# First full raw-Bass version of the DLRM tower: embedding gathers, two CIN layers by pair products split into three field groups, and a pipelined three-layer MLP over four chunks

A Trainium2 kernel in raw Bass, reviewed for correctness before it was run.

## The reference

~~~python
import numpy as np
import jax
import jax.numpy as jnp
def _softmax(x, axis=-1):
    return jax.nn.softmax(x, axis=axis)
def _gelu(x):
    return jax.nn.gelu(x, approximate=True)
def _silu(x):
    return jax.nn.silu(x)
def _sigmoid(x):
    return jax.nn.sigmoid(x)
def _layernorm(x, axis=-1, eps=1e-05):
    m = jnp.mean(x, axis=axis, keepdims=True)
    v = jnp.var(x, axis=axis, keepdims=True)
    return (x - m) / jnp.sqrt(v + eps)
def _scatter_add(tgt, idx, src, axis=0):
    return tgt.at[idx].add(src)
def _segment_sum(src, seg, n):
    return jax.ops.segment_sum(src, seg, n)
kernel_name = 'mk_dlrm_tower_d1_rec_r8_939ece'
def setup_inputs(seed: int=0):
    np.random.seed(seed)
    _w = jnp.asarray
    def _rec_inputs():
        import jax
        import jax.numpy as jnp
        _tk = jax.random.key(seed)
        dense_ctx = jax.random.normal(jax.random.fold_in(_tk, 190), (512, 16), jnp.float32)
        ids = jnp.stack([jax.random.randint(jax.random.fold_in(_tk, 200 + f), (512,), 0, v, jnp.int32) for f, v in enumerate([1000, 125000, 12500, 125000, 1250, 125000, 12500, 1250, 125000, 1000, 125000, 12500, 1000, 125000, 1250, 1000, 125000, 12500, 1000, 12500, 1000, 1000, 1250, 1000, 1000, 1000])], axis=1)
        tbl_0 = 0.05 * jax.random.normal(jax.random.fold_in(_tk, 500 + 0), (1000, 32), jnp.float32)
        tbl_1 = 0.05 * jax.random.normal(jax.random.fold_in(_tk, 500 + 1), (125000, 32), jnp.float32)
        tbl_2 = 0.05 * jax.random.normal(jax.random.fold_in(_tk, 500 + 2), (12500, 32), jnp.float32)
        tbl_3 = 0.05 * jax.random.normal(jax.random.fold_in(_tk, 500 + 3), (125000, 32), jnp.float32)
        tbl_4 = 0.05 * jax.random.normal(jax.random.fold_in(_tk, 500 + 4), (1250, 32), jnp.float32)
        tbl_5 = 0.05 * jax.random.normal(jax.random.fold_in(_tk, 500 + 5), (125000, 32), jnp.float32)
        tbl_6 = 0.05 * jax.random.normal(jax.random.fold_in(_tk, 500 + 6), (12500, 32), jnp.float32)
        tbl_7 = 0.05 * jax.random.normal(jax.random.fold_in(_tk, 500 + 7), (1250, 32), jnp.float32)
        tbl_8 = 0.05 * jax.random.normal(jax.random.fold_in(_tk, 500 + 8), (125000, 32), jnp.float32)
        tbl_9 = 0.05 * jax.random.normal(jax.random.fold_in(_tk, 500 + 9), (1000, 32), jnp.float32)
        tbl_10 = 0.05 * jax.random.normal(jax.random.fold_in(_tk, 500 + 10), (125000, 32), jnp.float32)
        tbl_11 = 0.05 * jax.random.normal(jax.random.fold_in(_tk, 500 + 11), (12500, 32), jnp.float32)
        tbl_12 = 0.05 * jax.random.normal(jax.random.fold_in(_tk, 500 + 12), (1000, 32), jnp.float32)
        tbl_13 = 0.05 * jax.random.normal(jax.random.fold_in(_tk, 500 + 13), (125000, 32), jnp.float32)
        tbl_14 = 0.05 * jax.random.normal(jax.random.fold_in(_tk, 500 + 14), (1250, 32), jnp.float32)
        tbl_15 = 0.05 * jax.random.normal(jax.random.fold_in(_tk, 500 + 15), (1000, 32), jnp.float32)
        tbl_16 = 0.05 * jax.random.normal(jax.random.fold_in(_tk, 500 + 16), (125000, 32), jnp.float32)
        tbl_17 = 0.05 * jax.random.normal(jax.random.fold_in(_tk, 500 + 17), (12500, 32), jnp.float32)
        tbl_18 = 0.05 * jax.random.normal(jax.random.fold_in(_tk, 500 + 18), (1000, 32), jnp.float32)
        tbl_19 = 0.05 * jax.random.normal(jax.random.fold_in(_tk, 500 + 19), (12500, 32), jnp.float32)
        tbl_20 = 0.05 * jax.random.normal(jax.random.fold_in(_tk, 500 + 20), (1000, 32), jnp.float32)
        tbl_21 = 0.05 * jax.random.normal(jax.random.fold_in(_tk, 500 + 21), (1000, 32), jnp.float32)
        tbl_22 = 0.05 * jax.random.normal(jax.random.fold_in(_tk, 500 + 22), (1250, 32), jnp.float32)
        tbl_23 = 0.05 * jax.random.normal(jax.random.fold_in(_tk, 500 + 23), (1000, 32), jnp.float32)
        tbl_24 = 0.05 * jax.random.normal(jax.random.fold_in(_tk, 500 + 24), (1000, 32), jnp.float32)
        tbl_25 = 0.05 * jax.random.normal(jax.random.fold_in(_tk, 500 + 25), (1000, 32), jnp.float32)
        _rk = jax.random.fold_in(_tk, 7)
        W_top1 = 0.0606339 * jax.random.normal(jax.random.fold_in(_tk, 801), (272, 512), jnp.float32)
        W_top2 = 0.0441942 * jax.random.normal(jax.random.fold_in(_tk, 802), (512, 256), jnp.float32)
        W_top3 = 0.0625 * jax.random.normal(jax.random.fold_in(_tk, 803), (256, 1), jnp.float32)
        b_top1 = jnp.zeros((512,), jnp.float32)
        b_top2 = jnp.zeros((256,), jnp.float32)
        return (dense_ctx, ids, tbl_0, tbl_1, tbl_2, tbl_3, tbl_4, tbl_5, tbl_6, tbl_7, tbl_8, tbl_9, tbl_10, tbl_11, tbl_12, tbl_13, tbl_14, tbl_15, tbl_16, tbl_17, tbl_18, tbl_19, tbl_20, tbl_21, tbl_22, tbl_23, tbl_24, tbl_25, W_top1, b_top1, W_top2, b_top2, W_top3)
    dense_ctx, ids, tbl_0, tbl_1, tbl_2, tbl_3, tbl_4, tbl_5, tbl_6, tbl_7, tbl_8, tbl_9, tbl_10, tbl_11, tbl_12, tbl_13, tbl_14, tbl_15, tbl_16, tbl_17, tbl_18, tbl_19, tbl_20, tbl_21, tbl_22, tbl_23, tbl_24, tbl_25, W_top1, b_top1, W_top2, b_top2, W_top3 = _rec_inputs()
    def _L0_rec_setup():
        import jax, jax.numpy as jnp
        import numpy as np
        M_FIELDS = 26
        H1 = 128
        H2 = 128
        BATCH = 256
        EMB_K = 32
        def _cin_layer(x_prev, x0, W, b):
            return jnp.einsum('bik,bjk,hij->bhk', x_prev, x0, W) + b[None, :, None]
        key = jax.random.key(seed)
        k0, k1, k2, k3, k4 = jax.random.split(key, 5)
        inputs = jax.random.normal(k0, (BATCH, M_FIELDS, EMB_K), dtype=jnp.float32)
        W1 = jax.random.normal(k1, (H1, M_FIELDS, M_FIELDS), dtype=jnp.float32) * 0.05
        b1 = jax.random.normal(k2, (H1,), dtype=jnp.float32) * 0.05
        W2 = jax.random.normal(k3, (H2, H1, M_FIELDS), dtype=jnp.float32) * 0.05
        b2 = jax.random.normal(k4, (H2,), dtype=jnp.float32) * 0.05
        return {'inputs': inputs, 'W1': W1, 'b1': b1, 'W2': W2, 'b2': b2}
    _L0_rec_all = _L0_rec_setup()
    _L0_rec_in = {k: v for k, v in _L0_rec_all.items() if k in ('W1', 'b1', 'W2', 'b2')}
    del _L0_rec_all
    return {'dense_ctx': dense_ctx, 'ids': ids, 'tbl_0': tbl_0, 'tbl_1': tbl_1, 'tbl_2': tbl_2, 'tbl_3': tbl_3, 'tbl_4': tbl_4, 'tbl_5': tbl_5, 'tbl_6': tbl_6, 'tbl_7': tbl_7, 'tbl_8': tbl_8, 'tbl_9': tbl_9, 'tbl_10': tbl_10, 'tbl_11': tbl_11, 'tbl_12': tbl_12, 'tbl_13': tbl_13, 'tbl_14': tbl_14, 'tbl_15': tbl_15, 'tbl_16': tbl_16, 'tbl_17': tbl_17, 'tbl_18': tbl_18, 'tbl_19': tbl_19, 'tbl_20': tbl_20, 'tbl_21': tbl_21, 'tbl_22': tbl_22, 'tbl_23': tbl_23, 'tbl_24': tbl_24, 'tbl_25': tbl_25, 'W_top1': W_top1, 'b_top1': b_top1, 'W_top2': W_top2, 'b_top2': b_top2, 'W_top3': W_top3, 'L0_rec_W1': _L0_rec_in['W1'], 'L0_rec_b1': _L0_rec_in['b1'], 'L0_rec_W2': _L0_rec_in['W2'], 'L0_rec_b2': _L0_rec_in['b2']}
def reference(dense_ctx, ids, tbl_0, tbl_1, tbl_2, tbl_3, tbl_4, tbl_5, tbl_6, tbl_7, tbl_8, tbl_9, tbl_10, tbl_11, tbl_12, tbl_13, tbl_14, tbl_15, tbl_16, tbl_17, tbl_18, tbl_19, tbl_20, tbl_21, tbl_22, tbl_23, tbl_24, tbl_25, W_top1, b_top1, W_top2, b_top2, W_top3, L0_rec_W1, L0_rec_b1, L0_rec_W2, L0_rec_b2):
    import jax
    import jax.numpy as jnp
    def _L0_rec_ref(inputs, W1, b1, W2, b2):
        import jax, jax.numpy as jnp
        import numpy as np
        M_FIELDS = 26
        H1 = 128
        H2 = 128
        BATCH = 256
        EMB_K = 32
        def _cin_layer(x_prev, x0, W, b):
            return jnp.einsum('bik,bjk,hij->bhk', x_prev, x0, W) + b[None, :, None]
        x1 = _cin_layer(inputs, inputs, W1, b1)
        x2 = _cin_layer(x1, inputs, W2, b2)
        res = jnp.concatenate([x1, x2], axis=1)
        return jnp.sum(res, axis=-1)
    e = jnp.stack([tbl_0[ids[:, 0]], tbl_1[ids[:, 1]], tbl_2[ids[:, 2]], tbl_3[ids[:, 3]], tbl_4[ids[:, 4]], tbl_5[ids[:, 5]], tbl_6[ids[:, 6]], tbl_7[ids[:, 7]], tbl_8[ids[:, 8]], tbl_9[ids[:, 9]], tbl_10[ids[:, 10]], tbl_11[ids[:, 11]], tbl_12[ids[:, 12]], tbl_13[ids[:, 13]], tbl_14[ids[:, 14]], tbl_15[ids[:, 15]], tbl_16[ids[:, 16]], tbl_17[ids[:, 17]], tbl_18[ids[:, 18]], tbl_19[ids[:, 19]], tbl_20[ids[:, 20]], tbl_21[ids[:, 21]], tbl_22[ids[:, 22]], tbl_23[ids[:, 23]], tbl_24[ids[:, 24]], tbl_25[ids[:, 25]]], axis=1)
    z = _L0_rec_ref(e, L0_rec_W1, L0_rec_b1, L0_rec_W2, L0_rec_b2)
    z = z.reshape(z.shape[0], -1)
    h = jnp.concatenate([z, dense_ctx], axis=1)
    h = jnp.maximum(h @ W_top1 + b_top1, 0.0)
    h = jnp.maximum(h @ W_top2 + b_top2, 0.0)
    y = h @ W_top3
    return y
_drawn_inputs = setup_inputs
def setup_inputs(seed=0):
    import zlib
    import numpy as np
    out = dict(_drawn_inputs(seed))
    spreads = {'b_top1': (0.0, 0.8), 'b_top2': (0.0, 0.8)}
    factors = {'tbl_0': 8.0,
     'tbl_1': 8.0,
     'tbl_2': 8.0,
     'tbl_3': 8.0,
     'tbl_4': 8.0,
     'tbl_5': 8.0,
     'tbl_6': 8.0,
     'tbl_7': 8.0,
     'tbl_8': 8.0,
     'tbl_9': 8.0,
     'tbl_10': 8.0,
     'tbl_11': 8.0,
     'tbl_12': 8.0,
     'tbl_13': 8.0,
     'tbl_14': 8.0,
     'tbl_15': 8.0,
     'tbl_16': 8.0,
     'tbl_17': 8.0,
     'tbl_18': 8.0,
     'tbl_19': 8.0,
     'tbl_20': 8.0,
     'tbl_21': 7.69,
     'tbl_22': 8.0,
     'tbl_23': 8.0,
     'tbl_24': 8.0,
     'tbl_25': 8.0,
     'L0_rec_W1': 7.893,
     'L0_rec_W2': 3.924,
     'dense_ctx': 5.185}
    for name, (base, spread) in spreads.items():
        noise = np.random.default_rng([zlib.crc32(name.encode()), seed]).standard_normal(out[name].shape)
        drawn = base * np.exp(spread * noise) if base else spread * noise
        out[name] = jnp.asarray(drawn.astype(out[name].dtype))
    for name, factor in factors.items():
        out[name] = (out[name] * factor).astype(out[name].dtype)
    return out
~~~

## The kernel

A first version; none has passed the check yet.

The kernel evaluates both CIN layers after summing over k, so it needs only products of two fields and their sums against a third. The fields are split into groups D, E and F. Same-group pairs go through a 127-row table and E×F pairs plus singles through a 99-row table, and the weights of the remaining cross pairs are folded into those rows once at the start. Four chunks of 128 samples then run through Pool gathers, DVE transposes and products, PE contractions and ACT evacuation. The MLP of one chunk overlaps the contractions of the next.

~~~python
import concourse.bass as bass
from concourse import mybir
from concourse.alu_op_type import AluOpType as ALU
from contextlib import ExitStack
FIELDS, K, BATCH, HID = 26, 32, 512, 128
CHUNK = 128
CHUNKS = BATCH // CHUNK
QUADS = 4
GROUPS = CHUNK // QUADS
STARTS, SIZES = (0, 8, 17), (8, 9, 9)
D, E, F = 0, 1, 2
PARTS = (E, F, D)
ND, NE, NF = SIZES
TRI = [n * (n + 1) // 2 for n in SIZES]
ROWS_AT = (0, TRI[0], TRI[0] + TRI[1])
ONE = sum(TRI)
NY = ONE + 1
NEF = NE * NF
NX = NEF + NE + NF
CY = FIELDS + 1
CX = ND + 1
PCOLS = NY + NX
CROSS = 225
RCOLS = NY + CROSS
YB, XB = 4, 8
U1, U2 = 512, 256
def shift_row(part, s):
    return ROWS_AT[part] + sum(SIZES[part] - t for t in range(s))
def tower_kernel(nc, dense_t, ids, tables, w_top1, b_top1, w_top2, b_top2, w_top3, w1, b1, w2t, b2, out):
    f32, i32 = mybir.dt.float32, mybir.dt.int32
    ACT = mybir.ActivationFunctionType
    assert NY <= 128 and NX <= 128 and NEF + ND * (NE + NF) == CROSS == NE * (ND + NF) + NF * ND
    with ExitStack() as ctx:
        def sb(name, shape, dt=f32):
            return ctx.enter_context(nc.sbuf_tensor(name, shape, dt))
        def sem(name):
            return ctx.enter_context(nc.semaphore(name))
        def view(t, offset, dims, at=0, parts=128):
            row = 1
            for n in t.shape[1:]:
                row *= n
            return bass.AP(t, at * row + offset, [[row, parts]] + [list(d) for d in dims])
        ids_all = sb("ids_all", [128, CHUNKS, FIELDS], i32)
        ids_now = sb("ids_now", [128, FIELDS], i32)
        rows = sb("rows", [128, FIELDS, K])
        emb = sb("emb", [128, GROUPS, FIELDS])
        blk = sb("blk", [128, GROUPS, QUADS, CY])
        prod = sb("prod", [128, GROUPS, PCOLS])
        t_y = sb("t_y", [NY, CY, CHUNK])
        t_x = sb("t_x", [NX, CX, CHUNK])
        w1_raw = sb("w1_raw", [128, FIELDS, FIELDS])
        wq = sb("wq", [128, FIELDS, FIELDS])
        w2 = sb("w2", [128, FIELDS, HID])
        wq_y = sb("wq_y", [128, NY])
        wq_cross = sb("wq_cross", [128, 3, CROSS])
        wq_x = sb("wq_x", [128, CX, NX])
        r = sb("r", [128, FIELDS, RCOLS])
        v_y = sb("v_y", [NY, FIELDS, HID])
        v_x = sb("v_x", [NEF, ND, HID])
        u_y = sb("u_y", [NY, HID])
        u_x = sb("u_x", [NX, CX, HID])
        ident = sb("ident", [128, 128])
        b2_col = sb("b2_col", [128, 1])
        kb2 = sb("kb2", [128, 1])
        z = sb("z", [128, 2, CHUNK])
        dense = sb("dense", [16, BATCH])
        wt1 = sb("wt1", [128, 2, U1])
        wt1d = sb("wt1d", [16, U1])
        bt1 = sb("bt1", [128, U1 // 128])
        wt2 = sb("wt2", [128, U1 // 128, U2])
        bt2 = sb("bt2", [128, U2 // 128])
        wt3 = sb("wt3", [128, U2 // 128])
        h1 = sb("h1", [128, U1 // 128, CHUNK])
        h2 = sb("h2", [128, U2 // 128, CHUNK])
        y = sb("y", [1, BATCH])
        bank = [ctx.enter_context(nc.psum_tensor(f"bank{n}", [128, 512], f32)) for n in range(8)]
        ps_y, ps_x = bank[0:2], bank[2:4]
        ps_z = bank[4:6]
        ps_h1, ps_h2 = bank[6], bank[7]
        ps_out = ps_h2[:, U2:U2 + CHUNK]
        ids_loaded, w1_loaded, w2_loaded, b1_loaded = sem("ids_loaded"), sem("w1_loaded"), sem("w2_loaded"), sem("b1_loaded")
        mlp_loaded, b2_loaded = sem("mlp_loaded"), sem("b2_loaded")
        ids_copied = sem("ids_copied")
        rows_in = [sem(f"rows_in{p}") for p in range(3)]
        rows_used = [sem(f"rows_used{p}") for p in range(3)]
        blk_copied = sem("blk_copied")
        presets = sem("presets")
        ident_ready = sem("ident_ready")
        dve_done = sem("dve_done")
        wq_ready = sem("wq_ready")
        cross_mm, cross_out = sem("cross_mm"), sem("cross_out")
        cross_added = sem("cross_added")
        turned, turned_out = sem("turned"), sem("turned_out")
        kb2_ready = sem("kb2_ready")
        prod_ready = sem("prod_ready")
        y_mm, x_mm = sem("y_mm"), sem("x_mm")
        y_out, x_out = sem("y_out"), sem("x_out")
        z2_mm, z1_mm, z2_out, z1_out = sem("z2_mm"), sem("z1_mm"), sem("z2_out"), sem("z1_out")
        h1_mm, h1_out, h2_mm, h2_out = sem("h1_mm"), sem("h1_out"), sem("h2_mm"), sem("h2_out")
        out_mm, out_out, stored = sem("out_mm"), sem("out_out"), sem("stored")
        NYB, NXB = GROUPS // YB, GROUPS // XB
        TURN_U = [("uy", 0, 1)] + [("ux", n, min(4, CX - n)) for n in range(0, CX, 4)]
        TURN_V = [("vx", n, 4) for n in range(0, ND, 4)] + [("vy", n, min(4, FIELDS - n)) for n in range(0, FIELDS, 4)]
        U1T, U2T = U1 // 128, U2 // 128
        CROSS_BANKS = 6
        block = ctx.enter_context(nc.Block())
        @block.sync
        def _(sp):
            sp.dma_start(ids_all[:, :, :], ids.rearrange("(c p) f -> p c f", p=CHUNK)).then_inc(ids_loaded, 16)
            sp.dma_start(w1_raw[:, :, :], w1).then_inc(w1_loaded, 16)
            half = FIELDS // 2
            sp.dma_start(w2[:, 0:half, :], w2t[:, 0:half, :]).then_inc(w2_loaded, 16)
            sp.dma_start(w2[:, half:, :], w2t[:, half:, :]).then_inc(w2_loaded, 16)
            sp.dma_start(wt1[:, :, :], w_top1[0:2 * HID, :].rearrange("(t p) n -> p t n", p=128)).then_inc(mlp_loaded, 16)
            sp.dma_start(wt1d[:, :], w_top1[2 * HID:, :]).then_inc(mlp_loaded, 16)
            sp.dma_start(dense[:, :], dense_t).then_inc(mlp_loaded, 16)
            sp.dma_start(wt2[:, :, :], w_top2.rearrange("(t p) n -> p t n", p=128)).then_inc(mlp_loaded, 16)
            sp.dma_start(bt1[:, :], b_top1).then_inc(mlp_loaded, 16)
            sp.dma_start(bt2[:, :], b_top2).then_inc(mlp_loaded, 16)
            sp.dma_start(wt3[:, :], w_top3).then_inc(mlp_loaded, 16)
            sp.wait_ge(out_out, CHUNKS)
            sp.dma_start(out, y[:, :]).then_inc(stored, 16)
            sp.wait_ge(stored, 16)
        MLP_LOADS = 7 * 16
        @block.gpsimd
        def _(pool):
            pool.memset(ident[:, :], 0.0).then_inc(ident_ready, 1)
            pool.wait_ge(ident_ready, 1)
            pool.affine_select(out=ident[:, :], in_=ident[:, :], compare_op=ALU.not_equal, fill=1.0, base=0,
                               pattern=[[-1, 128]], channel_multiplier=1).then_inc(ident_ready, 1)
            pool.wait_ge(ids_loaded, 16)
            def gather(c, first):
                for n, p in enumerate(PARTS):
                    at, size = STARTS[p], SIZES[p]
                    if not first:
                        pool.wait_ge(rows_used[p], c)
                    pool.tensor_copy(ids_now[:, at:at + size], ids_all[:, c, at:at + size]).then_inc(ids_copied, 1)
                    pool.wait_ge(ids_copied, 3 * c + n + 1)
                    pool.nop(nofuse=True)
                    for f in range(at, at + size):
                        pool.indirect_dma_start(
                            rows[:, f, :], None, tables[f],
                            bass.IndirectOffsetOnAxis(ap=ids_now[:, f:f + 1], axis=0)).then_inc(rows_in[p], 16)
            gather(0, True)
            with pool.Fori(1, CHUNKS) as c:
                gather(c, False)
        def diagonal(part, s):
            return view(wq, STARTS[part] * (FIELDS + 1) + s, [(FIELDS + 1, SIZES[part] - s)])
        @block.vector
        def _(dve):
            steps = [0]
            def settle(instruction):
                steps[0] += 1
                instruction.then_inc(dve_done, 1)
                dve.wait_ge(dve_done, steps[0])
            dve.memset(wq_x[:, :, :], 0.0)
            settle(dve.memset(blk[:, :, :, :], 0.0))
            for q in range(QUADS):
                dve.memset(blk[32 * q:32 * q + 32, :, q, 0:1], 1.0)
            dve.memset(prod[:, :, ONE:ONE + 1], 1.0).then_inc(presets, 1)
            dve.wait_ge(w1_loaded, 16)
            settle(dve.tensor_tensor(wq[:, :, :], w1_raw[:, :, :], w1_raw[:, :, :].rearrange("p a b -> p b a"), ALU.add))
            settle(dve.tensor_copy(view(wq, 0, [(FIELDS + 1, FIELDS)]), view(w1_raw, 0, [(FIELDS + 1, FIELDS)])))
            d0, e0, f0 = STARTS
            for p in range(3):
                for s in range(SIZES[p]):
                    at = shift_row(p, s)
                    dve.tensor_copy(wq_y[:, at:at + SIZES[p] - s], diagonal(p, s))
            def block_of(out_t, offset, a0, na, c0, nc_):
                step = nc_
                if isinstance(offset, tuple):
                    offset, step = offset
                return dve.tensor_copy(view(out_t, offset, [(step, na), (1, nc_)]), wq[:, a0:a0 + na, c0:c0 + nc_])
            block_of(wq_cross, 0, e0, NE, f0, NF)
            block_of(wq_cross, NEF, d0, ND, e0, NE + NF)
            block_of(wq_cross, (CROSS, ND + NF), e0, NE, d0, ND)
            block_of(wq_cross, (CROSS + ND, ND + NF), e0, NE, f0, NF)
            block_of(wq_cross, CROSS + NE * (ND + NF), f0, NF, d0, ND)
            block_of(wq_cross, 2 * CROSS, f0, NF, d0, ND + NE)
            block_of(wq_cross, 2 * CROSS + NF * (ND + NE), e0, NE, d0, ND).then_inc(wq_ready, 1)
            block_of(wq_x, 0, e0, NE, f0, NF)
            dve.tensor_copy(view(wq_x, NX + NEF, [(NX, ND), (1, NE + NF)]),
                            wq[:, e0:, 0:ND].rearrange("p i j -> p j i")).then_inc(wq_ready, 1)
            def products(c, first):
                for p in PARTS:
                    at, size = STARTS[p], SIZES[p]
                    dve.wait_ge(rows_in[p], 16 * size * (c + 1))
                    if not first:
                        dve.wait_ge(blk_copied, 3 * c)
                    dve.transpose(emb[:, :, at:at + size].rearrange("p g f -> p f g"),
                                  rows[:, at:at + size, :]).then_inc(rows_used[p], 1)
                    dve.wait_ge(rows_used[p], c + 1)
                    if p == PARTS[0] and not first:
                        dve.wait_ge(x_mm, NXB * c)
                    for s in range(size):
                        row = shift_row(p, s)
                        last = dve.tensor_tensor(prod[:, :, row:row + size - s], emb[:, :, at:at + size - s],
                                                 emb[:, :, at + s:at + size], ALU.mult)
                    if p == F:
                        one_f = [(FIELDS, GROUPS), (0, NE), (1, NF)]
                        e_one = [(FIELDS, GROUPS), (1, NE), (0, NF)]
                        dve.tensor_tensor(view(prod, NY, [(PCOLS, GROUPS), (NF, NE), (1, NF)]),
                                          view(emb, e0, e_one), view(emb, f0, one_f), ALU.mult)
                        dve.tensor_copy(prod[:, :, NY + NEF:], emb[:, :, e0:])
                last.then_inc(prod_ready, 1)
            products(0, True)
            dve.wait_ge(cross_out, FIELDS)
            other, single = NY, NY + NEF
            wide = ND + NE
            def add_cross(which):
                for s in range(which, ND):
                    rows_at = shift_row(D, s)
                    dst = view(r, e0 * RCOLS + rows_at, [(1, ND - s), (RCOLS, NE + NF)])
                    src = single + ((s * RCOLS) if which == 0 else s * (NE + NF))
                    dve.tensor_tensor(dst, dst, view(r, src, [(RCOLS + NE + NF, ND - s), (1, NE + NF)]), ALU.add)
                for p, o in ((E, F), (F, E)):
                    for s in range(which, SIZES[p]):
                        rows_at = shift_row(p, s)
                        src = STARTS[p] * RCOLS + other + ((s * RCOLS) if which == 0 else s * wide)
                        for c0, n, slot in ((0, ND, 0), (STARTS[o], SIZES[o], ND)):
                            dst = view(r, c0 * RCOLS + rows_at, [(1, SIZES[p] - s), (RCOLS, n)])
                            dve.tensor_tensor(dst, dst, view(r, src + slot, [(RCOLS + wide, SIZES[p] - s), (1, n)]), ALU.add)
                dst = view(r, NY, [(NF, NE), (1, NF), (RCOLS, ND)])
                tail = NY + NE * wide
                if which == 0:
                    src = view(r, f0 * RCOLS + tail, [(ND, NE), (RCOLS, NF), (1, ND)])
                else:
                    src = view(r, e0 * RCOLS + tail, [(RCOLS, NE), (ND, NF), (1, ND)])
                return dve.tensor_tensor(dst, dst, src, ALU.add)
            settle(add_cross(0))
            add_cross(1).then_inc(cross_added, 1)
            with dve.Fori(1, CHUNKS) as c:
                products(c, False)
        @block.scalar
        def _(act):
            act.dma_start(wq_y[:, ONE:ONE + 1], b1).then_inc(b1_loaded, 16)
            act.dma_start(b2_col[:, :], b2).then_inc(b2_loaded, 16)
            act.wait_ge(b2_loaded, 16)
            act.activation(kb2[:, :], b2_col[:, :], ACT.Copy, scale=float(K)).then_inc(kb2_ready, 1)
            act.wait_ge(kb2_ready, 1)
            for c in range(FIELDS):
                act.wait_ge(cross_mm, c + 1)
                act.activation(r[:, c, :], bank[c % CROSS_BANKS][:, 0:RCOLS], ACT.Copy).then_inc(cross_out, 1)
            def turn_out(turns, first):
                for n, (what, c0, m) in enumerate(turns):
                    dst = {"uy": u_y, "ux": u_x, "vx": v_x, "vy": v_y}[what]
                    src = bank[(first + n) % 8]
                    act.wait_ge(turned, first + n + 1)
                    if what == "uy":
                        ins = act.activation(u_y[:, :], src[0:NY, 0:HID], ACT.Copy)
                    else:
                        ins = act.activation(dst[:, c0:c0 + m, :].rearrange("p c h -> p (c h)"),
                                             src[0:dst.shape[0], 0:m * HID], ACT.Copy)
                    ins.then_inc(turned_out, 1)
            def blk_copy(c, first):
                for n, p in enumerate(PARTS):
                    at, size = STARTS[p], SIZES[p]
                    act.wait_ge(rows_used[p], c + 1)
                    if n == 0 and not first:
                        act.wait_ge(x_mm, NXB * c)
                    for q in range(QUADS):
                        ins = act.activation(blk[32 * q:32 * q + 32, :, q, 1 + at:1 + at + size],
                                             emb[32 * q:32 * q + 32, :, at:at + size], ACT.Copy)
                    ins.then_inc(blk_copied, 1)
            def t_out(c):
                for n in range(NYB):
                    act.wait_ge(y_mm, NYB * c + n + 1)
                    act.activation(
                        view(t_y, n * YB, [(32, QUADS), (CHUNK, CY), (1, YB)], parts=NY),
                        view(ps_y[n % 2], 0, [(CY, QUADS), (1, CY), (QUADS * CY, YB)], parts=NY),
                        ACT.Copy).then_inc(y_out, 1)
                    if n % 2 == 1:
                        m = n // 2
                        act.wait_ge(x_mm, NXB * c + m + 1)
                        act.activation(
                            view(t_x, m * XB, [(32, QUADS), (CHUNK, CX), (1, XB)], parts=NX),
                            view(ps_x[m % 2], 0, [(CX, QUADS), (1, CX), (QUADS * CX, XB)], parts=NX),
                            ACT.Copy).then_inc(x_out, 1)
            def z_out(c, which, mm, done, bias):
                act.wait_ge(mm, c + 1)
                if bias is None:
                    act.activation(z[:, which, :], ps_z[which][:, 0:CHUNK], ACT.Copy).then_inc(done, 1)
                else:
                    act.activation(z[:, which, :], ps_z[which][:, 0:CHUNK], ACT.Identity, bias=bias).then_inc(done, 1)
            def h1_relu(c):
                act.wait_ge(h1_mm, c + 1)
                for t in range(U1T):
                    ins = act.activation(h1[:, t, :], ps_h1[:, t * CHUNK:(t + 1) * CHUNK], ACT.Relu, bias=bt1[:, t:t + 1])
                ins.then_inc(h1_out, 1)
            def h2_relu(c):
                act.wait_ge(h2_mm, c + 1)
                for t in range(U2T):
                    ins = act.activation(h2[:, t, :], ps_h2[:, t * CHUNK:(t + 1) * CHUNK], ACT.Relu, bias=bt2[:, t:t + 1])
                ins.then_inc(h2_out, 1)
            def out_copy(c):
                act.wait_ge(out_mm, c + 1)
                act.activation(y[0:1, bass.ts(c, CHUNK)], ps_out[0:1, :], ACT.Copy).then_inc(out_out, 1)
            def chunk(c, first, last):
                t_out(c)
                if not first:
                    h1_relu(c - 1)
                if not last:
                    blk_copy(c + 1, False)
                if first:
                    turn_out(TURN_V, len(TURN_U))
                z_out(c, 1, z2_mm, z2_out, kb2[:, 0:1])
                if not first:
                    h2_relu(c - 1)
                z_out(c, 0, z1_mm, z1_out, None)
                if not first:
                    out_copy(c - 1)
            act.wait_ge(presets, 1)
            blk_copy(0, True)
            turn_out(TURN_U, 0)
            act.wait_ge(mlp_loaded, MLP_LOADS)
            chunk(0, True, False)
            with act.Fori(1, CHUNKS - 1) as c:
                chunk(c, False, False)
            chunk(CHUNKS - 1, False, True)
            h1_relu(CHUNKS - 1)
            h2_relu(CHUNKS - 1)
            out_copy(CHUNKS - 1)
        @block.tensor
        def _(pe):
            part_of = [p for p in range(3) for _ in range(SIZES[p])]
            pe.wait_ge(wq_ready, 1)
            pe.wait_ge(w2_loaded, 32)
            pe.wait_ge(b1_loaded, 16)
            for c in range(FIELDS):
                if c >= CROSS_BANKS:
                    pe.wait_ge(cross_out, c - CROSS_BANKS + 1)
                ps = bank[c % CROSS_BANKS]
                pe.matmul(ps[:, 0:NY], w2[:, c, :], wq_y[:, :], start=True, stop=True)
                pe.matmul(ps[:, NY:RCOLS], w2[:, c, :], wq_cross[:, part_of[c], :], start=True, stop=True).then_inc(cross_mm, 1)
            def turn(turns, first):
                for n, (what, c0, m) in enumerate(turns):
                    if first + n >= 8:
                        pe.wait_ge(turned_out, first + n - 7)
                    ps = bank[(first + n) % 8]
                    for j in range(m):
                        src = {"uy": wq_y[:, :], "ux": wq_x[:, min(c0 + j, CX - 1), :],
                               "vx": r[:, c0 + j, NY:NY + NEF], "vy": r[:, c0 + j, 0:NY]}[what]
                        ins = pe.transpose(ps[0:src.shape[1], j * HID:(j + 1) * HID], src, ident[:, :])
                    ins.then_inc(turned, 1)
            def t_matmuls(c, first):
                pe.wait_ge(prod_ready, c + 1)
                pe.wait_ge(blk_copied, 3 * (c + 1))
                for n in range(NYB):
                    if not first or n >= 2:
                        pe.wait_ge(y_out, NYB * c + n - 1)
                    for j in range(YB):
                        g = n * YB + j
                        ins = pe.matmul(ps_y[n % 2][0:NY, j * QUADS * CY:(j + 1) * QUADS * CY], prod[:, g, 0:NY],
                                        blk[:, g, :, :].rearrange("p q c -> p (q c)"), start=True, stop=True)
                    ins.then_inc(y_mm, 1)
                    if n % 2 == 1:
                        m = n // 2
                        if not first or m >= 2:
                            pe.wait_ge(x_out, NXB * c + m - 1)
                        for j in range(XB):
                            g = m * XB + j
                            ins = pe.matmul(ps_x[m % 2][0:NX, j * QUADS * CX:(j + 1) * QUADS * CX], prod[:, g, NY:],
                                            blk[:, g, :, 0:CX], start=True, stop=True)
                        ins.then_inc(x_mm, 1)
            def z2_matmuls(c, first):
                pe.wait_ge(y_out, NYB * (c + 1))
                pe.wait_ge(x_out, NXB * (c + 1))
                if not first:
                    pe.wait_ge(z2_out, c)
                for j in range(ND):
                    pe.matmul(ps_z[1][:, 0:CHUNK], v_x[:, j, :], t_x[0:NEF, 1 + j, :], start=(j == 0), stop=False)
                for j in range(FIELDS):
                    ins = pe.matmul(ps_z[1][:, 0:CHUNK], v_y[:, j, :], t_y[:, 1 + j, :], start=False, stop=(j == FIELDS - 1))
                ins.then_inc(z2_mm, 1)
            def z1_matmuls(c, first):
                if not first:
                    pe.wait_ge(z1_out, c)
                pe.matmul(ps_z[0][:, 0:CHUNK], u_y[:, :], t_y[:, 0, :], start=True, stop=False)
                for j in range(CX):
                    ins = pe.matmul(ps_z[0][:, 0:CHUNK], u_x[:, j, :], t_x[:, j, :], start=False, stop=(j == CX - 1))
                ins.then_inc(z1_mm, 1)
            def mlp1(c):
                pe.wait_ge(z1_out, c + 1)
                pe.wait_ge(z2_out, c + 1)
                for t in range(U1T):
                    ps = ps_h1[:, t * CHUNK:(t + 1) * CHUNK]
                    pe.matmul(ps, wt1d[:, t * 128:(t + 1) * 128], dense[:, bass.ts(c, CHUNK)], start=True, stop=False)
                    for k in range(2):
                        ins = pe.matmul(ps, wt1[:, k, t * 128:(t + 1) * 128], z[:, k, :], start=False, stop=(k == 1))
                ins.then_inc(h1_mm, 1)
            def mlp2(c):
                pe.wait_ge(h1_out, c + 1)
                for t in range(U2T):
                    for k in range(U1T):
                        ins = pe.matmul(ps_h2[:, t * CHUNK:(t + 1) * CHUNK], wt2[:, k, t * 128:(t + 1) * 128],
                                        h1[:, k, :], start=(k == 0), stop=(k == U1T - 1))
                ins.then_inc(h2_mm, 1)
            def mlp3(c):
                pe.wait_ge(h2_out, c + 1)
                for k in range(U2T):
                    ins = pe.matmul(ps_out[0:1, :], wt3[:, k:k + 1], h2[:, k, :], start=(k == 0), stop=(k == U2T - 1))
                ins.then_inc(out_mm, 1)
            def chunk(c):
                t_matmuls(c, False)
                mlp1(c - 1)
                z2_matmuls(c, False)
                mlp2(c - 1)
                z1_matmuls(c, False)
                mlp3(c - 1)
            pe.wait_ge(cross_out, FIELDS)
            pe.wait_ge(ident_ready, 2)
            pe.wait_ge(wq_ready, 2)
            turn(TURN_U, 0)
            pe.wait_ge(turned_out, len(TURN_U))
            t_matmuls(0, True)
            pe.wait_ge(cross_added, 1)
            pe.wait_ge(y_out, NYB)
            pe.wait_ge(x_out, NXB)
            turn(TURN_V, len(TURN_U))
            pe.wait_ge(turned_out, len(TURN_U) + len(TURN_V))
            pe.wait_ge(mlp_loaded, MLP_LOADS)
            z2_matmuls(0, True)
            z1_matmuls(0, True)
            with pe.Fori(1, CHUNKS) as c:
                chunk(c)
            mlp1(CHUNKS - 1)
            mlp2(CHUNKS - 1)
            mlp3(CHUNKS - 1)
def kernel(**inputs):
    import numpy as np
    import concourse.bacc as bacc
    from concourse.bass_utils import run_bass_kernel_spmd
    nc = bacc.Bacc("TRN2", target_bir_lowering=False, num_devices=1)
    laid_out = {
        "dense_t": np.ascontiguousarray(np.transpose(inputs["dense_ctx"])),
        "ids": np.ascontiguousarray(inputs["ids"]),
        "w_top1": np.ascontiguousarray(inputs["W_top1"]),
        "b_top1": np.ascontiguousarray(np.transpose(np.reshape(inputs["b_top1"], (4, 128)))),
        "w_top2": np.ascontiguousarray(inputs["W_top2"]),
        "b_top2": np.ascontiguousarray(np.transpose(np.reshape(inputs["b_top2"], (2, 128)))),
        "w_top3": np.ascontiguousarray(np.transpose(np.reshape(inputs["W_top3"], (2, 128)))),
        "w1": np.ascontiguousarray(inputs["L0_rec_W1"]),
        "b1": np.ascontiguousarray(np.reshape(inputs["L0_rec_b1"], (128, 1))),
        "w2t": np.ascontiguousarray(np.transpose(inputs["L0_rec_W2"], (1, 2, 0))),
        "b2": np.ascontiguousarray(np.reshape(inputs["L0_rec_b2"], (128, 1))),
    }
    for f in range(FIELDS):
        laid_out[f"tbl_{f}"] = np.ascontiguousarray(inputs[f"tbl_{f}"])
    dram = {name: nc.dram_tensor(name, a.shape, mybir.dt.from_np(a.dtype), kind="ExternalInput").ap()
            for name, a in laid_out.items()}
    out = nc.dram_tensor("scores", (1, BATCH), mybir.dt.float32, kind="ExternalOutput").ap()
    tower_kernel(nc, dram["dense_t"], dram["ids"], [dram[f"tbl_{f}"] for f in range(FIELDS)],
                 dram["w_top1"], dram["b_top1"], dram["w_top2"], dram["b_top2"], dram["w_top3"],
                 dram["w1"], dram["b1"], dram["w2t"], dram["b2"], out)
    result = run_bass_kernel_spmd(nc, [laid_out], core_ids=[0])
    return np.reshape(result.results[0]["scores"], (BATCH, 1))
~~~

## The check

The check is the build for the chip, then a run in the instruction-level simulator with its race detector on. The run must end, and the outputs must be finite and agree with the reference within bounds. The ways it can end:

A. it passes
B. a data race: two accesses to the same memory (SBUF, PSUM or DRAM) that nothing orders, a PSUM bank conflict among them
C. a semaphore race: a wait that different increments can meet, or an increment or clear that is not ordered with a wait and can change what the wait sees
D. deadlock or hang: instructions wait on each other for ever, whether the build finds the cycle, the simulator stops, or the run times out
E. NaN or inf turns up in an output or on the way
F. wrong values: finite, but they differ from the reference by more than the check allows
G. a read of memory that was never written or still holds another tile's data, or an access out of bounds
H. the build refuses the kernel: no space, an operand or instruction that the hardware rules do not allow, or a check of the builder such as low-precision accumulation
I. the chip stops the program with an error

## The review, before the run

**Space.** The SBUF tensors add up to about 172 KB per partition, under the roughly 208 KB usable. All eight PSUM banks are used. Widths are 352 (cross), 432 (`ps_y`), 288 (`ps_x`) and 512 (`ps_h1`), each within one bank.

**Gathers.** Chunk c of part p waits `pool.wait_ge(rows_used[p], c)`. The DVE transpose that raised it had waited `16 * size * (c + 1)`, the total of all its DMAs. Rewrites of `rows` and `ids_now` are therefore ordered, and no partial sum can satisfy the wait. `ids_copied` reaches 3c+n+1 in order.

**emb, blk, prod.**
- A transpose into `emb` waits `blk_copied >= 3*c`, so ACT has finished copying the previous chunk.
- Products wait `rows_used[p] >= c+1` for the read after write, and `x_mm >= NXB*c` before `prod` is overwritten. The last X matmul follows the last Y matmul on PE, so that wait covers both.
- `blk_copy(c+1)` waits `x_mm >= 4(c+1)`. The zeros and ones in `blk` are covered by `settle` and `presets`.
- `last.then_inc(prod_ready, 1)` sits outside the part loop, so it fires once per chunk and matches `prod_ready >= c+1`.

**PSUM banks.**
- Cross: bank c%6 waits `cross_out >= c-5`.
- Turns: 4 U turns use banks 0–3, and 9 V turns use banks 4–7, 0–3, 4. Index 8 waits `turned_out >= 1` and index 12 waits 5. `y_out` 8 and `x_out` 4 are waited before V.
- `ps_y` at n=0 of chunk c waits 8c−1, exactly the evacuation of n=6 in chunk c−1. `ps_x` is analogous.
- Bank 7 holds `ps_h2` and `ps_out`. `mlp2(c)` waits `h1_out >= c+1`, and ACT runs `h1_relu(c)` after `out_copy(c-1)`, so there is no collision.
- Bank 6: `mlp1(c)` waits `z2_out`, which follows `h1_relu(c-1)`.
- Each accumulation group closes before another start flag in its bank.

**t_y, t_x, z, h1, h2.** Each ACT overwrite waits on a PE increment that follows the last PE reader in program order. For example, `y_mm` of chunk c comes after `z1_matmuls(c-1)`.

**Deadlock.** ACT's `blk_copy(1)` precedes `turn_out(TURN_V)`. It needs the chunk-1 transposes, which need `blk_copied >= 3` and the next gather. PE's `mlp1(c-1)` needs z outputs from ACT's previous chunk. The tail covers chunk 3 on both engines. No cycle was found.

**Layout and algebra.**
- The block transpose gives `emb[32q+k, g, f]` for sample 32q+g, and `t_out` writes column 32q+g.
- Off-diagonal `wq` is w1 plus its transpose, and the diagonal is restored after a `settle`.
- Row ONE sums to 32, giving 32·b1. `kb2` gives 32·b2.
- `add_cross(0)` reads `r[d_{i+s}, (d_i, x)]` and `add_cross(1)` reads `r[d_i, (d_{i+s}, x)]` with s starting at 1, so squares count once.
- E×F×D uses tail 280 in both forms. Sources and destinations are disjoint within a pass, and `settle(add_cross(0))` separates the passes.

**Uninitialised reads.** All 226 `prod` columns, all of `blk` and all of `wq_x` are written. In `t_out`, ACT reads only 127 or 99 PSUM partitions.

**Numerics.** Everything is fp32. Copy, Identity and Relu need no delicate table.

**Least trust.** The E transpose of chunk c overwrites `emb` with only program order after DVE's own chunk c−1 product reads, because the `x_mm` wait comes later. This is a write after read on one in-order engine. The Trainium skill's Vector engine page warns about same-engine read after write, and each of those here has a wait. Exact footprints matter too, since `emb` parts and `r` columns interleave. Smaller doubts are builder acceptance of the strided 3-D `dve.transpose` output, the 3-D moving operand `blk[:, g, :, 0:CX]` against a 2-D output, and the many register-valued waits.

Chances: A 0.69, B 0.10, C 0.02, D 0.03, E 0.01, F 0.05, G 0.02, H 0.07, I 0.01.

Forecast: A

## The result

The version passed the check.

## Why

No earlier try and no run with a part left out is shown. One pass, with the race detector on, stands behind the accesses as a whole. What follows is read from the code.

**`emb` between DVE and ACT.** Each transpose of a later chunk first runs `dve.wait_ge(blk_copied, 3 * c)`, so ACT has finished all three copies of the previous chunk. Without that wait, DVE could overwrite E columns that ACT was still copying into `blk`; F and D also stand behind the `x_mm` wait. DVE's own earlier reads are also closed off. F and D are rewritten only after the `x_mm` wait, which traces back to the previous `prod_ready`. E's last readers stand before the previous chunk's D transpose, and DVE waited on that transpose's `rows_used[D]`.

**`prod` and `blk` against PE.** DVE's first product and ACT's first block copy both wait for `NXB * c`, that is 4c, X batches. The last X batch follows the last Y batch on PE, so one wait protects both readers. `x_mm` rises four times per chunk. A multiplier of 3 could have released the buffers with at least one X batch still to run.

**Gathers.** A part has `size` DMAs per chunk, each adding 16. DVE waits for `16 * size * (c + 1)`, the full total. Pool starts the next gather only at `rows_used[p] >= c`, so no increment of a later chunk can fill the count early.

**PSUM reuse.** Before Y batch n, except the first two of chunk 0, PE waits for `NYB * c + n - 1`. At n=2 of chunk 0 this is 1, the evacuation of batch 0 from the same bank. One less would let PE write a bank ACT was reading. In the setup, cross field 6 returns to bank 0 after `cross_out >= 1`, and turn 8 returns after `turned_out >= 1`.

**Accumulation groups sharing a bank.** Four groups share `ps_h1`; `ps_h2` holds two, with `ps_out` in the same bank. Each runs all its k steps before the next group's start. A later start clears status bits, not finished data. With the k loop outside the t loop, a second start would have cleared the first group's bits, and its partial sum would have been overwritten.

**Folding the weights.** The two `add_cross` passes share all destinations except the squares, which the first pass alone updates. `settle(add_cross(0))` puts a wait between them. The second pass starts at s=1, so a square gets one contribution and a mixed pair two. Starting it at s=0 would have counted squares twice. The pair-field blocks sit at 127 + 9·17 = 280 in both forms of the E×F×D sum.

**Layout.** The block transpose puts sample 32q+g in quadrant q, group g. The zeros in `blk` keep the four samples of a group apart in one contraction, and the view of `t_y` writes step 32 for q and step 1 for the group. The row of ones sums to 32, which yields the 32·b1 that the sum over k requires. `kb2` does the same for b2.

**No cycle.** In chunk 0, ACT places `blk_copy(c + 1, False)` before `turn_out(TURN_V, len(TURN_U))`. That copy needs the X batches of chunk 0 and the transposes of chunk 1, which need the first copies and the second gather. PE's V turns need `cross_added`, which DVE raises before its loop. Neither chain leads back to the V evacuation.

**Not settled.** The pass does not show how close the outputs came to the bounds. It does not show which waits are strictly needed, and it gives no account of the `pool.nop(nofuse=True)` after the index copy. The slips named above were not run.

## On a chip

The pass leaves open real engine timing: the Trainium skill's Vector engine page reports stale same-engine reads after writes on trn2 when no semaphore stands between, and in this code each such read has a wait. E's rewrite of `emb` relies on a wait for a later instruction of the in-order DVE queue, which is read from the code; nothing shown tests it on a chip. Nothing shown gives the speed or the numerical margin there either.

## The review in hindsight

The forecast of A was right. The step that decided it was tracing each reused buffer to a later wait with numbers, such as "`ps_y` at n=0 of chunk c waits 8c−1", together with the check that squares count once in the two `add_cross` passes.

One statement was too weak. The review says the E transpose "overwrites `emb` with only program order after DVE's own chunk c−1 product reads". It looked only at the `x_mm` wait, which does come later. The part order is (E, F, D). The last reads of E are the E×F product and the copy of singles in part F. After them DVE issues the D transpose and runs `dve.wait_ge(rows_used[p], c + 1)` on it. A completed later DVE instruction therefore stands between those reads and the rewrite. F and D are ordered more directly, since `x_mm` depends on the previous `prod_ready`.

Working this out would have answered the first doubt under least trust and could have justified less than 0.10 on B. The section on deadlock was also thin: it gave the main chain of chunk 0 but not the V turns' need of `cross_added`.

## What to carry to other kernels

In a hand-synchronised pipeline, follow each reused buffer back from its overwrite to its last reader. A wait on a later instruction of the same in-order engine, or on a consumer further down the chain, may already cover that reader. Write out semaphore totals for the first, second and last trip, and check a two-bank wait against the batch that last used that bank. When several accumulation groups share a PSUM bank, check that each finishes before another one starts.
